# A change to a kernel

A Trainium2 kernel in raw Bass. Each change is traced through the code before it is run; then its result is given, and at the end why.

## The inputs

From the reference program:

~~~python
kernel_name = 'mk_recurrent_d2_jaxref_r8_03f8a8'
~~~

The reference program's inputs, by name, type and shape:

~~~text
L0_attn_x: float32 [8, 512, 128]
L0_attn_Wz: float32 [128, 128]
L0_attn_bz: float32 [128]
L0_attn_Wx: float32 [128, 128]
L0_attn_bx: float32 [128]
L0_attn_WB: float32 [128, 16]
L0_attn_bB: float32 [16]
L0_attn_WC: float32 [128, 16]
L0_attn_bC: float32 [16]
L0_attn_Wdt: float32 [128, 128]
L0_attn_bdt: float32 [128]
L0_attn_A_log: float32 [128, 16]
L0_attn_Wout: float32 [128, 128]
L0_attn_bout: float32 [128]
L0_ffn_router_w: float32 [8, 128]
L0_ffn_w1_w: float32 [8, 512, 128]
L0_ffn_w1_b: float32 [8, 512]
L0_ffn_w2_w: float32 [8, 128, 512]
L0_ffn_w2_b: float32 [8, 128]
L0_ffn_wg_w: float32 [8, 512, 128]
L0_ffn_wg_b: float32 [8, 512]
L1_attn_WQ: float32 [128, 128]
L1_attn_WK: float32 [128, 128]
L1_attn_WV: float32 [128, 128]
L1_ffn_w_ln1: float32 [128]
L1_ffn_Wq: float32 [128, 1024]
L1_ffn_Wkva: float32 [128, 48]
L1_ffn_Wkvb: float32 [16, 512]
L1_ffn_Wo: float32 [1024, 128]
L1_ffn_w_ln2: float32 [128]
L1_ffn_Wgate: float32 [128, 8]
L1_ffn_expert_bias: float32 [8]
L1_ffn_Wg: float32 [8, 128, 64]
L1_ffn_Wu: float32 [8, 128, 64]
L1_ffn_Wd: float32 [8, 64, 128]
L1_ffn_sWg: float32 [1, 128, 64]
L1_ffn_sWu: float32 [1, 128, 64]
L1_ffn_sWd: float32 [1, 64, 128]
~~~

## The kernel

This version passes the check below. Parts that the changes do not touch are left out, as marked.

~~~python
from contextlib import ExitStack
import numpy as np
import concourse.bass as bass
from concourse import mybir
ALU = mybir.AluOpType
ACT = mybir.ActivationFunctionType
AX = mybir.AxisListType.X
F32 = mybir.dt.float32
BF16 = mybir.dt.bfloat16
F32R = mybir.dt.float32r
U32 = mybir.dt.uint32
P = 128
B, L = 8, 512
J = L // P
NS = 16
E, FF = 8, 512
# ... lines 17 to 21 left out
MT = E * I1 // P
# ... lines 23 to 38 left out
    ("before", [P, P]), ("ones", [P, P]), ("steps", [P, T]), ("tiles", [P, NT]),
# ... lines 40 to 46 left out
LAYER0_ONLY = {"before", "ones", "steps", "tiles", "router0"}
# ... lines 48 to 51 left out
COUNTS = ("before", "ones", "steps", "tiles")
# ... lines 53 to 57 left out
def two_layers(nc, x, w, out, xs, ys):
    with ExitStack() as ctx:
        def sb(name, shape, dt=F32):
            return ctx.enter_context(nc.sbuf_tensor(name, shape, dt))
        def sems(names, scope=ctx):
            return [scope.enter_context(nc.semaphore(n)) for n in names.split()]
# ... lines 64 to 70 left out
        bank = [ctx.enter_context(nc.psum_tensor(f"bank{i}", [P, 2, L], F32)) for i in range(4)]
        def bk(i):
            return bank[i // 2][:, i % 2, :]
# ... lines 74 to 118 left out
    def link(ins):
        count[0] += 1
        ins.then_inc(sem, 1)
        eng.wait_ge(sem, count[0])
# ... lines 123 to 129 left out
def scan_tiles(nc, ctx):
    def sb(name, shape, dt=F32):
        return ctx.enter_context(nc.sbuf_tensor("sc_" + name, shape, dt))
# ... lines 133 to 139 left out
class Scan:
# ... lines 141 to 173 left out
        af, v, s, c = self.nc.scalar.activation, self.v, self.s, self.c
# ... lines 175 to 189 left out
    def decay(self, act, b, k):
# ... lines 191 to 195 left out
        for j in range(PER):
            state = PER * k + j
            last = self.nc.scalar.activation(self.v["a"][:, n % 2, j, 1:L], self.v["dt"][:, 1:L], ACT.Exp,
                                             scale=self.neg_a[:, state:state + 1])
# ... lines 200 to 246 left out
        to = v["ub"] if k >= 1 else v["y"]
# ... lines 248 to 266 left out
def route(nc, sems_of_stage, bk, c, x, xs, t):
# ... lines 268 to 271 left out
    with ExitStack() as own:
        def sb(name, shape, dt=F32):
            return own.enter_context(nc.sbuf_tensor(name, shape, dt))
# ... lines 275 to 289 left out
        slot = sb("slot", [P, T, E])
# ... lines 291 to 312 left out
        with nc.Block() as block:
            @block.sync
            def _(sp):
# ... lines 316 to 332 left out
                late = 0
# ... lines 334 to 372 left out
            def _(pe):
                mm = nc.tensor.matmul
# ... lines 375 to 381 left out
                            last = nc.tensor.transpose(bk(b % 4)[:, j * P:(j + 1) * P], rows_all[:, b * J + j, :], c["ident"][:])
# ... lines 383 to 471 left out
            def _(pool):
                link = chain_of(pool, s["pool_chain"])
                g_ = nc.gpsimd
# ... lines 475 to 609 left out
def experts0(nc, sems_of_stage, bk, c, xs, ys, t):
# ... lines 611 to 613 left out
    with ExitStack() as own:
        def sb(name, shape, dt=F32):
            return own.enter_context(nc.sbuf_tensor(name, shape, dt))
# ... lines 617 to 639 left out
        with nc.Block() as block:
            @block.sync
            def _(sp):
# ... lines 643 to 652 left out
                for m in range(NT):
                    w, half = divmod(m, 2)
# ... lines 655 to 665 left out
            def _(pe):
                mm = nc.tensor.matmul
# ... lines 668 to 673 left out
                        last = nc.tensor.transpose(bk(4)[:, i * P:(i + 1) * P], xrow[:, 2 * w + i, :], c["ident"][:])
# ... lines 675 to 737 left out
            def _(act):
# ... lines 739 to 767 left out
                def late(m):
                    at = chunk_due(m)
                    return m >= 2 and at is not None and at[1] % 2 == 0
# ... lines 771 to 844 left out
def top_two(v, dve, link, t, s, turn):
    prob, small, gates, rank, cmp_a, cmp_b, c = (t[k] for k in "prob small gates rank cmp_a cmp_b c".split())
# ... lines 847 to 861 left out
    v.tensor_tensor(gates[:], gates[:], over(2), ALU.mult).then_inc(s["gates_ready"], 1)
SLOTS = 24
WHEN = dict(
# ... lines 865 to 867 left out
    heads_a=27, heads_b=30, squares=31, roots2=31, scale2=32, turn2=33, router=35, rank=38, gates_a=38, gates_b=39, ups_a=39, ups_b=40, ups_c=41,
# ... lines 869 to 879 left out
LAST_SLOT = SLOTS * B - 1
RING = 3
HEADS_KEPT = 5
ROWS_KEPT = 3
DENS, INVERT, SPREAD, TAKE = 7, 8, 8, 11
def layer1(nc, sems_of_stage, bk, bank, c, x, ys, out, t):
# ... lines 886 to 889 left out
    with ExitStack() as own:
        def sb(name, shape, dt=F32):
            return own.enter_context(nc.sbuf_tensor(name, shape, dt))
        xt = sb("xt", [P, 3, J, P])
        xn = sb("xn", [P, ROWS_KEPT, J, P])
# ... lines 895 to 897 left out
        mean_sq, rrms2, ssq = sb("mean_sq", [P, J]), sb("rrms2", [P, J]), sb("ssq", [P, J])
        expert_out = sb("expert_out", [P, 2, J, P])
        grow0 = sb("grow0", [P, J, P])
        xr = grow0
        prob, small = sb("prob", [P, J, E]), sb("small", [P, J, 4])
        rank, gates = sb("rank", [P, J, E]), sb("gates", [P, J, E])
        srow = sb("srow", [P, 2, J, P])
        kk = sb("kk", [P, 2, L])
# ... lines 906 to 908 left out
        q_all = sb("q_all", [P, 3, 4, L], F32R)
        q_kind = sb("q_kind", [P, 3, L])
# ... lines 911 to 916 stand in the diff
        dens, recs, rec_wide = sb("dens", [P, 16]), sb("recs", [P, 16]), sb("rec_wide", [P, L])
        work_a, work_b = sb("work_a", [P, L]), sb("work_b", [P, L])
# ... lines 919 to 921 left out
        x2 = sb("x2", [P, J, P])
        hm = sb("hm", [P, MT + 1, L])
# ... lines 924 to 926 left out
        xm, xm_t, ffn = work_a, work_b, work_a
        def rows_of(tile):
            return tile[:].rearrange("p (j d) -> p j d", j=J)
        names = ("x_in moe0_ready tanh0_ready grow_ready var_ready rstd_ready rrms_ready xn_ready xnt_psum xnt_ready xr_ready xrt_psum xrt_ready "
                 "xts_in k_psum k_used kk_ready kr_ready rope_psum rope_used rope_ready lat_psum lat_ready vaug_psum vaug_ready "
                 "qk1_psum qk1_ready v1_psum v1_ready s1_psum max1_ready p1_ready pt_psum pt_ready rden1_ready av1_psum srow_ready "
# ... lines 933 to 939 stand in the diff
        rows_gathered = t["rows_gathered"]
# ... lines 941 to 943 left out
        query_groups = (((3, 0),), ((2, 0), (0, 3 * P)), ((1, 0),))
# ... lines 945 to 953 stand in the diff
                eng.wait_ge(s["rope_ready"], 2 * m + kind + 1)
# ... lines 955 to 972 left out
        def quad_due(slot, after):
            quad, rest = divmod(slot - after, 6)
            return quad if rest == 0 and 0 <= quad < 4 * B else None
        QUADS, SLOT0, SLOT1 = 4 * B, -SLOTS - 6, SLOTS * B + SLOTS + 2
        with nc.Block() as block:
            @block.sync
            def _(sp):
                def fetch_x(b):
                    if b >= 3:
                        sp.wait_ge(s["out_ready"], b - 2)
# ... lines 983 to 1020 left out
                def store(b):
                    sp.wait_ge(s["out_ready"], b + 1)
                    sp.dma_start(out[b].rearrange("(j p) d -> p j d", p=P), rows_of(ffn)).then_inc(s["stored"], 16)
                fetch_x(0)
                for slot in range(SLOT0, SLOT1):
# ... lines 1026 to 1045 left out
                    if slot == WHEN["latents0"]:
# ... lines 1047 to 1049 left out
                        spread_gates(b)
                    if (at := scan_due(slot, "fetch")) is not None:
# ... lines 1052 to 1058 stand in the diff
            def _(pe):
                mm = nc.tensor.matmul
                tr = nc.tensor.transpose
                ident = c["ident"]
                held = {}
                def claim(n, taker, count):
                    if n in held:
                        pe.wait_ge(*held[n])
                    held[n] = (taker, count)
                    return bk(n)
                def keep_clock(to, n):
                    for _ in range(n):
                        mm(to[:, 0:L], t["ident16"][:], t["mask16"][:].unsqueeze(1).to_broadcast([P, J, P]), start=True, stop=True)
                def scores(slot):
# ... lines 1073 to 1079 left out
                    if slot >= 1:
                        pe.wait_ge(s["p_ready"], slot)
# ... lines 1082 to 1138 left out
                def rows_to_t(to, rows, sem):
                    for j in range(J):
                        last = tr(to[:, j * P:(j + 1) * P], rows[:, j, :], ident[:])
                    last.then_inc(s[sem], 1)
# ... lines 1143 to 1153 left out
                def gate_part(b, n, to):
                    mm(claim(to, s["silu1_ready"], (MT + 1) * b + n + 1), c["wg1"][:, n * P:(n + 1) * P], xm_t[:],
                       start=True, stop=True).then_inc(s["g1_psum"], 1)
                def up_part(b, n, to):
                    mm(claim(to, s["hm1_ready"], (MT + 1) * b + n + 1), c["wu1"][:, n * P:(n + 1) * P], xm_t[:],
                       start=True, stop=True).then_inc(s["u1_psum"], 1)
                def down_part(b, j, to):
                    for n in range(MT + 1):
                        last = mm(to[:, j * P:(j + 1) * P], hm[:, n, j * P:(j + 1) * P], c["wd1"][:, n * P:(n + 1) * P],
                                  start=(n == 0), stop=(n == MT))
                    return last
                def heads_part(to, b, g, j):
                    return mm(to[:, j * P:(j + 1) * P], o[:, (4 * b + g) % HEADS_KEPT, j * P:(j + 1) * P], wvo[:, g, :],
                              start=(g == 0 and j == 0), stop=(g == 3 and j == J - 1))
                def last_reciprocals():
                    turned_dens = claim(6, s["den_ready"], 1)
                    wide = claim(7, s["yn_ready"], QUADS)
                    rows = o[:, (QUADS - 1) % HEADS_KEPT, :]
                    pe.wait_ge(s["o_ready"], QUADS)
# ... lines 1173 to 1186 stand in the diff
                    if 0 <= slot < SLOTS * B:
                        scores(slot)
                    if 0 <= quad < QUADS:
                        maxima(quad, j)
                    if 0 <= slot < SLOTS * B:
# ... lines 1192 to 1204 left out
                    if (at := scan_due(slot, "z")) is not None:
                        scan.project("z", claim(at[1], scan.s["sc_z"], at[0] + 1), xn_ts[:])
                    if (at := scan_due(slot, "bc")) is not None:
                        pe.wait_ge(s["xts_in"], 16 * (at[0] - SCANNED + 1))
                        scan.project("bc", claim(at[1], scan.s["sc_bc"], at[0] + 1), xn_ts[:])
                    if (at := scan_due(slot, "dt")) is not None:
# ... lines 1211 to 1223 stand in the diff
                        last.then_inc(s["att_psum"], 1)
                    if (b := due(slot, "turn_xn")) is not None:
                        to = claim(7, s["xnt_ready"], b + 1)
                        if b == 0:
                            keep_clock(to, 34)
                        pe.wait_ge(s["xn_ready"], b + 1)
                        rows_to_t(to, xn[:, b % ROWS_KEPT, :, :], "xnt_psum")
                    if (b := due(slot, "turn_xr")) is not None:
                        pe.wait_ge(s["xr_ready"], b + 1)
                        rows_to_t(claim(6, s["xrt_ready"], b + 1), xr, "xrt_psum")
                    if (b := due(slot, "turn2")) is not None:
                        to = claim(7, s["xmt_ready"], b + 1)
# ... lines 1236 to 1242 stand in the diff
                        pe.wait_ge(s["xrt_ready"], b + 1)
                        mm(claim(5, s["k_used"], b + 1), wk_kind[:, 0, :], xr_t[:], start=True, stop=True)
                        mm(claim(6, s["k_used"], b + 1), wk_kind[:, 1, :], xr_t[:], start=True, stop=True).then_inc(s["k_psum"], 1)
                    if (b := due(slot, "router")) is not None:
                        pe.wait_ge(s["xmt_ready"], b + 1)
                        to = claim(7, s["logits_used"], b + 1)
# ... lines 1249 to 1259 left out
                    if (b := due(slot, "values")) is not None:
                        if b == 0:
                            keep_clock(bk(3), 7)
                        to = claim(5, s["vaug_ready"], b + 1)
# ... lines 1264 to 1298 stand in the diff
                        to = claim(6, s["gates_t_ready"], b + 1)
                        tr(to[0:J * E, 0:P], gates[:].rearrange("p j e -> p (j e)"), ident[:]).then_inc(s["gates_psum"], 1)
                    if (b := due(slot, "qk1")) is not None:
                        pe.wait_ge(s["xnt_ready"], b + 1)
                        mm(claim(5, s["qk1_ready"], 2 * b + 1), c["wq1"][:], xn_t[:], start=True, stop=True).then_inc(s["qk1_psum"], 1)
                        mm(claim(6, s["qk1_ready"], 2 * b + 2), c["wk1"][:], xn_t[:], start=True, stop=True).then_inc(s["qk1_psum"], 1)
# ... lines 1305 to 1326 left out
                    if (b := due(slot, "average1")) is not None:
                        pe.wait_ge(s["pt_ready"], 3 * b + 3)
                        pe.wait_ge(s["v1_ready"], b + 1)
                        to = claim(5, s["srow_ready"], b + 1)
                        for i in range(J):
                            for kt in range(i + 1):
                                gk, col = {0: (0, 0), 1: (1, 0), 3: (1, 3 * P), 2: (2, 0)}[kt]
# ... lines 1334 to 1347 stand in the diff
                    if slot == LAST_SLOT:
                        to = claim(5, s["moe_ready"], B - 1)
                        pe.wait_ge(s["hm_ready"], B - 1)
                        down_part(B - 2, 0, to)
            @block.scalar
            def _(act):
                af = nc.scalar.activation
                def exponentials(slot):
# ... lines 1356 to 1361 left out
                    af(probs[:, slot % RING, :, 0:width], bank[1][:, :, 0:width], ACT.Exp, scale=0.125).then_inc(s["p_ready"], 1)
                def take_quad(quad):
                    act.wait_ge(s["av_done"], KG * (quad + 1))
                    if quad >= HEADS_KEPT:
                        act.wait_ge(s["att_psum"], (quad - HEADS_KEPT) // 4 + 1)
                    af(o[:, quad % HEADS_KEPT, :], bk(4), ACT.Copy).then_inc(s["o_ready"], 1)
                def take_maxima(quad):
# ... lines 1369 to 1371 left out
                    af(neg_max_t[:, quad % 2, :], bk(7)[0:4 * J, 0:P], ACT.Copy).then_inc(s["nmt_ready"], 1)
                def latents(b, tile):
# ... lines 1374 to 1379 left out
                    af(q_kind[:, 2, :], bk(6 + tile), ACT.Copy).then_inc(s["lat_ready"], 1)
                def silus(b, first, last_n, banks):
                    for n, at in zip(range(first, last_n), banks):
                        act.wait_ge(s["g1_psum"], (MT + 1) * b + n + 1)
                        if n == 0 and b >= 1:
                            act.wait_ge(s["moe_psum"], b)
                        af(hm[:, n, :], bk(at), ACT.Silu).then_inc(s["silu1_ready"], 1)
                for slot in range(SLOT0, SLOT1):
# ... lines 1388 to 1403 left out
                    if due(slot, "silu0") == 0:
                        for j in range(J):
                            act.wait_ge(s["moe0_parts"], j + 1)
                            af(grow0[:, j, :], expert_out[:, 0, j, :], ACT.Tanh, scale=0.5).then_inc(s["tanh0_parts"], 1)
# ... lines 1408 to 1417 stand in the diff
                        af(xn_t[:], bk(7), ACT.Copy).then_inc(s["xnt_ready"], 1)
                    if (b := due(slot, "turn_xr")) is not None:
                        act.wait_ge(s["xrt_psum"], b + 1)
                        af(xr_t[:], bk(6), ACT.Copy, scale=c["ln1"][:]).then_inc(s["xrt_ready"], 1)
                    if (b := due(slot, "turn2")) is not None:
                        act.wait_ge(s["xmt_psum"], b + 1)
                        act.wait_ge(s["ssq_ready"], b + 1)
                        af(xm_t[:], bk(7), ACT.Copy, scale=c["ln2"][:]).then_inc(s["xmt_ready"], 1)
# ... lines 1426 to 1428 left out
                    if (b := due(slot, "key")) is not None:
                        act.wait_ge(s["kk_ready"], b + 1)
                        af(kr[:, b % 2, :], kk[:, b % 2, :], ACT.Copy).then_inc(s["kr_ready"], 1)
                    if (b := due(slot, "latents0")) is not None:
                        latents(b, 0)
                    if slot == WHEN["latents0"]:
                        query_rows(act, 0, 0, 1)
                    if (b := due(slot, "latents1")) is not None:
                        latents(b, 1)
# ... lines 1438 to 1451 stand in the diff
                            act.wait_ge(s["gates_out"], 16 * b)
                        af(gates_rows, bk(6)[0:J * E, 0:P], ACT.Copy).then_inc(s["gates_t_ready"], 1)
                    if (b := due(slot, "qk1")) is not None:
                        for n, to in ((0, q1), (1, k1)):
                            act.wait_ge(s["qk1_psum"], 2 * b + n + 1)
                            af(to[:], bk(5 + n), ACT.Copy, scale=(float(P) ** -0.5 if n == 0 else 1.0)).then_inc(s["qk1_ready"], 1)
                        act.wait_ge(s["v1_psum"], b + 1)
                        af(v1[:].rearrange("p j d -> p (j d)"), bk(7), ACT.Copy).then_inc(s["v1_ready"], 1)
                    if (b := due(slot, "scores1")) is not None:
                        act.wait_ge(s["max1_ready"], b + 1)
                        act.wait_ge(q_in[1], 96 * (b + 1))
                        for g in range(KG):
                            for i, at in query_groups[g]:
                                n = (i + 1) * P
                                last = af(p1[:, g, at:at + n], bk(5 + g)[:, at:at + n], ACT.Exp, bias=neg_max1[:, i:i + 1],
                                          accum_out=den1[:, i:i + 1])
                            last.then_inc(s["p1_ready"], 1)
                    if (b := due(slot, "turn1")) is not None:
                        if b >= 2:
                            act.wait_ge(s["hm_ready"], b - 1)
                        for g in range(KG):
                            width = sum(L - kt * P for kt, _ in key_groups[g])
                            act.wait_ge(s["pt_psum"], 3 * b + g + 1)
# ... lines 1475 to 1486 stand in the diff
                                scan.load_rows(pool, SCANNED, k, what)
                    for what, ahead in ((0, 7), (1, 5)):
                        if (at := chunk_due(slot, -ahead)) is not None and at > (SCANNED, 1):
                            if at == (SCANNED, 2) and what == 0:
                                pool.wait_ge(q_in[0], 96)
                            scan.load_rows(pool, *at, what)
                    if (b := due(slot, "gather")) is not None:
                        if b == 1:
                            pool.wait_ge(s["grow_parts"], J)
# ... lines 1496 to 1503 left out
                    if (b := due(slot, "roots")) is not None:
                        pool.wait_ge(s["var_ready"], b + 1)
                        link(g_.tensor_scalar(spread2[:], mv[:, :, 1], EPS, None, ALU.add))
                        g_.tensor_tensor(rstd[:], spread2[:], t["minus_half"][:], ALU.pow).then_inc(s["rstd_ready"], 1)
# ... lines 1508 to 1511 left out
                        g_.tensor_tensor(rrms[:], spread2[:], t["minus_half"][:], ALU.pow).then_inc(s["rrms_ready"], 1)
                    if (b := due(slot, "roots2")) is not None:
                        pool.wait_ge(s["ssq_ready"], b + 1)
                        link(g_.tensor_scalar(mean_sq[:], ssq[:], 1.0 / P, EPS, ALU.mult, ALU.add))
                        g_.tensor_tensor(rrms2[:], mean_sq[:], t["minus_half"][:], ALU.pow).then_inc(s["rrms2_ready"], 1)
            @block.vector
            def _(dve):
# ... lines 1519 to 1527 left out
                    v.scalar_tensor_tensor(grow0[:, j, :], grow0[:, j, :], 1.0, expert_out[:, 0, j, :], ALU.add, ALU.mult).then_inc(s["grow_parts"], 1)
# ... lines 1529 to 1534 left out
                def reduce_maxima(quad, j):
# ... lines 1536 to 1542 left out
                    last.then_inc(s["max_used"], 1)
                def rope(b, tile):
# ... lines 1545 to 1556 left out
                    v.tensor_tensor(q_kind[:, 1, :], bk(5), sin_q[:], ALU.mult)
                    v.tensor_tensor(turned[:, 1, :], bk(6), cos_q[:], ALU.mult).then_inc(s["rope_used"], 1)
# ... lines 1559 to 1564 stand in the diff
                    v.tensor_tensor(hm[:, n, :], bk(at), hm[:, n, :], ALU.mult).then_inc(s["hm1_ready"], 1)
                scan.finish(dve, SCANNED - 1, bk(2))
                for slot in range(SLOT0, SLOT1):
                    quad, j = divmod(slot + LEAD, 6)
                    if 0 <= quad < QUADS:
# ... lines 1570 to 1582 left out
                    if (at := scan_due(slot, "gate")) is not None:
                        scan.gate(dve, at[0])
# ... lines 1585 to 1593 stand in the diff
                        dve.wait_ge(s["x_in"], 16)
                        for j in range(J):
# ... lines 1596 to 1613 left out
                    if (b := due(slot, "end0")) is not None and b >= 1:
                        dve.wait_ge(s["tanh0_ready"], b)
                        v.scalar_tensor_tensor(grow0[:], grow0[:], 1.0, expert_out[:, 0, :, :], ALU.add, ALU.mult).then_inc(s["grow_ready"], 1)
                        dve.wait_ge(s["grow_ready"], b)
                        dve.wait_ge(scan.s["sc_rows"], b + 1)
                        link(v.scalar_tensor_tensor(grow0[:], t["scan"]["rows"][:, b % 3, :, :], 0.5, grow0[:], ALU.mult, ALU.mult))
                        dve.wait_ge(s["x_in"], 16 * (b + 1))
                        link(v.tensor_tensor(xt[:, b % 3, :, :], xt[:, b % 3, :, :], grow0[:], ALU.add))
                        for j in range(J):
                            last = v.bn_stats(stats[:, j, :], xt[:, b % 3, j, :])
                        link(last)
# ... lines 1625 to 1633 stand in the diff
                            dve.wait_ge(s["x2_ready"], b - ROWS_KEPT + 1)
                        for j in range(J):
                            last = v.tensor_scalar(xn[:, b % ROWS_KEPT, j, :], xt[:, b % 3, j, :], mv[:, j, 0:1], rstd[:, j:j + 1],
                                                   ALU.subtract, ALU.mult)
                        last.then_inc(s["xn_ready"], 1)
                    if (b := due(slot, "scale")) is not None:
                        dve.wait_ge(s["xn_ready"], b + 1)
                        dve.wait_ge(s["rrms_ready"], b + 1)
                        v.tensor_tensor(xr[:], xn[:, b % ROWS_KEPT, :, :], rrms[:].unsqueeze(2).to_broadcast([P, J, P]), ALU.mult).then_inc(s["xr_ready"], 1)
# ... lines 1643 to 1651 stand in the diff
                            dve.wait_ge(s["rope_ready"], 4 * b)
                        v.tensor_tensor(kk[:, b % 2, :], bk(5), cos_k[:], ALU.mult)
                        v.scalar_tensor_tensor(turned[:, 0, :], bk(6), c["one_row"][:], sin_k[:], ALU.add, ALU.mult).then_inc(s["k_used"], 1)
                        dve.wait_ge(s["k_used"], b + 1)
                        v.tensor_tensor(kk[:, b % 2, :], kk[:, b % 2, :], turned[:, 0, :], ALU.add).then_inc(s["kk_ready"], 1)
                    if (b := due(slot, "router")) is not None:
                        dve.wait_ge(s["logits_psum"], b + 1)
                        v.tensor_tensor(prob[:], bk(7).rearrange("p (j e) -> p j e", j=J)[:, :, 0:E],
                                        c["bias1"][:].unsqueeze(1).to_broadcast([P, J, E]), ALU.add).then_inc(s["logits_used"], 1)
# ... lines 1661 to 1666 left out
                    if (b := due(slot, "rank")) is not None:
                        if b >= 1:
# ... lines 1669 to 1681 stand in the diff
                            dve.wait_ge(s["s1_psum"], 3 * b + g + 1)
# ... lines 1683 to 1694 stand in the diff
                        v.tensor_tensor(hm[:, 0:MT, :], hm[:, 0:MT, :], gate_wide[:], ALU.mult).then_inc(s["hm_ready"], 1)
                    if (at := scan_due(slot, "make_dt")) is not None:
# ... lines 1697 to 1699 left out
                    if (b := due(slot, "turn1")) is not None:
                        dve.wait_ge(s["p1_ready"], 3 * b + 3)
# ... lines 1702 to 1712 stand in the diff
                        dve.wait_ge(s["rden1_ready"], b + 1)
                        if b >= 2:
                            dve.wait_ge(s["out_ready"], b - 1)
                        v.tensor_tensor(srow[:, b % 2, :, :], bk(5).rearrange("p (j d) -> p j d", j=J),
                                        rden1[:].unsqueeze(2).to_broadcast([P, J, P]), ALU.mult).then_inc(s["srow_ready"], 1)
                    if (quad := quad_due(slot, INVERT)) is not None and quad < QUADS - 1:
                        dve.wait_ge(s["dens_in"], 16 * (quad + 1))
# ... lines 1720 to 1728 stand in the diff
    lane = rows % 64
    freq = (1.0 / np.float32(100000.0) ** (np.arange(0, ROPE, 2, dtype=np.float32) / np.float32(ROPE))).astype(np.float32)
# ... lines 1731 to 1813 left out
~~~

## The check

Each version is built for the chip and then run in the instruction-level simulator with its race detector on. The run must end, and the outputs must be finite and agree with the reference within bounds. A version can fail by a data race, a semaphore race, a deadlock, NaN or inf, wrong values, a read of memory that it has not written, or a refusal by the build. The simulator fills memory that was never written with NaN and refuses most reads of bytes that still belong to an earlier tile. The race detector takes semaphore waits and drains, with what follows from them, as order. Queue order serves between TensorE's matmuls and transposes, except in the row-tile case below; on another engine it does not order a compute instruction's write after an earlier compute instruction's read, whatever the distance. It also counts as data races, when nothing orders them, two engines on one PSUM bank and 32-partition quadrant, reads included; two matmuls from different row tiles of one tiling mode into one bank and quadrant; and two Pool instructions in which different Q7 cores both read or both write the same 16 partitions, the cores being counted from each operand's start partition. A wait on an engine's compute instruction covers its earlier compute instructions. Most reads of SBUF or PSUM bytes last written under another tensor's name are refused, padding included.

## Change 1, to the kernel above

~~~diff
--- before.py
+++ after.py
@@ -911,6 +911,7 @@
         neg_max = sb("neg_max", [P, 2, 4, J])
         turned_rows = sb("turned_rows", [32 + J * E, 2, P])
         neg_max_t, gates_t = turned_rows[0:4 * J, :, :], kk[32:32 + E, 0, :]
+        pick_two = kk[32:32 + E, 1, :]
         gates_rows = turned_rows[32:32 + J * E, 0, :]
         probs = sb("probs", [P, RING, 2, L])
         o = sb("o", [P, HEADS_KEPT, L])
@@ -933,7 +934,7 @@
                  "wide_psum den_psum den_ready rec_psum max_psum max_used nmt_psum nmt_ready st_psum p_ready av_done o_ready dens_in recip_ready rec_out rec_in yn_ready "
                  "att_psum x2_ready ssq_ready rrms2_ready xm_ready xmt_psum xmt_ready logits_psum logits_used shifted exp_ready gates_ready "
                  "gates_psum gates_t_ready gates_out gates_in g1_psum silu1_ready u1_psum hm1_ready hm_ready moe_psum moe_ready tanh_ready "
-                 "out_ready stored dve_chain pool_chain moe0_parts tanh0_parts grow_parts")
+                 "out_ready stored dve_chain pool_chain moe0_parts tanh0_parts grow_parts pick_ready")
         s = dict(zip(names.split(), sems_of_stage(" ".join("l1_" + n for n in names.split()), own, taken)))
         max_in = sems_of_stage("l1_max_in0 l1_max_in1", own, taken)
         q_in = sems_of_stage("l1_q_in0 l1_q_in1", own, taken)
@@ -945,9 +946,13 @@
         def due(slot, what):
             b, rest = divmod(slot - WHEN[what], SLOTS)
             return b if rest == 0 and 0 <= b < B else None
-        def late(slot, what):
-            b = due(slot - 3, what)
+        def late(slot, what, by=3):
+            b = due(slot - by, what)
             return b if b == B - 2 else b if (b := due(slot, what)) != B - 2 else None
+        def x2_of(b):
+            return x2[:] if b < B - 1 else xn[:, b % ROWS_KEPT, :, :]
+        def xm_of(b):
+            return rows_of(xm) if b < B - 1 else grow0[:]
         def query_rows(eng, b, tile, kind):
             m = 2 * b + tile
             if kind < 2:
@@ -1052,7 +1057,7 @@
                         fetch_turned(at[0])
                     if (at := scan_due(slot, "store")) is not None:
                         scan.store_bc(sp, at[0])
-                    if (b := late(slot, "result")) is not None:
+                    if (b := late(slot, "result", 8)) is not None:
                         store(b)
                 sp.wait_ge(s["stored"], 16 * B)
             @block.tensor
@@ -1173,14 +1178,52 @@
                     for j in range(J):
                         last = mm(turned_dens[:, 4 * j:4 * j + 4], rows[:, j * P:(j + 1) * P], ident[:, LAT:P:32], start=True, stop=True)
                     last.then_inc(s["den_psum"], 1)
-                    down_part(B - 2, 2, bk(5))
+                    pe.wait_ge(s["yn_ready"], QUADS - 2)
+                    for j in range(J):
+                        for g in range(2):
+                            heads_part(bk(2), B - 1, g, j)
                     pe.wait_ge(s["den_ready"], 1)
                     for j in range(J):
                         for h in range(4):
                             last = mm(wide[32 * h:32 * h + 32, j * P:(j + 1) * P], prob[:, j, h:h + 1].to_broadcast([P, 32]), ident[:],
                                       start=True, stop=True)
                     last.then_inc(s["rec_psum"], 1)
+                    for g in range(2, 4):
+                        pe.wait_ge(s["yn_ready"], QUADS - 3 + g)
+                        for j in range(J):
+                            last = heads_part(bk(2), B - 1, g, j)
+                    last.then_inc(s["att_psum"], 1)
+                    down_part(B - 2, 2, bk(5))
                     down_part(B - 2, 3, bk(5)).then_inc(s["moe_psum"], 1)
+                def last_experts():
+                    b = B - 1
+                    pe.wait_ge(s["max_used"], 6 * QUADS)
+                    for n, to in enumerate((7, 5, 6, 4, 1)):
+                        gate_part(b, n, to)
+                    up_part(b, 0, 0)
+                    pe.wait_ge(s["x2_ready"], B)
+                    up_part(b, 1, 2)
+                    pe.wait_ge(s["gates_ready"], B)
+                    for j in range(J):
+                        last = tr(bk(3)[0:E, j * P:(j + 1) * P], gates[:, j, :], ident[:])
+                    last.then_inc(s["gates_psum"], 1)
+                    for n, to in ((2, 7), (3, 5), (4, 6)):
+                        up_part(b, n, to)
+                    pe.wait_ge(s["gates_t_ready"], B)
+                    pe.wait_ge(s["pick_ready"], 1)
+                    for n, to in enumerate((4, 1, 0, 2)):
+                        mm(claim(to, s["hm_ready"], B + n), pick_two[:, n * P:(n + 1) * P], gates_t, start=True, stop=True).then_inc(s["wide_psum"], 1)
+                def last_down():
+                    b = B - 1
+                    to = claim(5, s["moe_ready"], B)
+                    pe.wait_ge(s["hm1_ready"], (MT + 1) * B)
+                    for n in (MT, 0, 1, 2, 3):
+                        if n < MT:
+                            pe.wait_ge(s["hm_ready"], B + n)
+                        for j in range(J):
+                            last = mm(to[:, j * P:(j + 1) * P], hm[:, n, j * P:(j + 1) * P], c["wd1"][:, n * P:(n + 1) * P],
+                                      start=(n == MT and j == 0), stop=(n == MT - 1 and j == J - 1))
+                    last.then_inc(s["moe_psum"], 1)
                 scan.project_out(pe, SCANNED - 1, bk(2))
                 for slot in range(SLOT0, SLOT1):
                     quad, j = divmod(slot + LEAD, 6)
@@ -1211,13 +1254,13 @@
                         scan.project("dt", claim(at[1], scan.s["sc_dtr"], at[0] + 1), xn_ts[:])
                     if (at := scan_due(slot, "x")) is not None:
                         scan.project("x", claim(at[1], scan.s["sc_u"], at[0] + 1), xn_ts[:])
-                    if (b := due(slot, "heads_a")) is not None:
+                    if (b := due(slot, "heads_a")) is not None and b < B - 1:
                         to = claim(5, s["x2_ready"], b + 1)
                         pe.wait_ge(s["yn_ready"], 4 * b + 3)
                         for j in range(J):
                             for g in range(3):
                                 heads_part(to, b, g, j)
-                    if (b := due(slot, "heads_b")) is not None:
+                    if (b := due(slot, "heads_b")) is not None and b < B - 1:
                         pe.wait_ge(s["yn_ready"], 4 * (b + 1))
                         for j in range(J):
                             last = heads_part(bk(5), b, 3, j)
@@ -1236,7 +1279,7 @@
                         if b == B - 1:
                             keep_clock(to, 16)
                         pe.wait_ge(s["xm_ready"], b + 1)
-                        rows_to_t(to, rows_of(xm), "xmt_psum")
+                        rows_to_t(to, xm_of(b), "xmt_psum")
                     if (b := due(slot, "key")) is not None:
                         if b == 0:
                             keep_clock(bk(3), 3)
@@ -1264,35 +1307,22 @@
                         for j in range(J):
                             last = mm(to[:, j * P:(j + 1) * P], xr_t[:, j * P:(j + 1) * P], c["wlat"][:].unsqueeze(1).to_broadcast([P, P // LAT, LAT]), start=True, stop=True)
                         last.then_inc(s["vaug_psum"], 1)
-                    if (b := due(slot, "gates_a")) is not None:
+                    if due(slot, "gates_a") == B - 1:
+                        last_experts()
+                    elif (b := due(slot, "gates_a")) is not None:
                         gate_part(b, 0, 7)
                         gate_part(b, 1, 5)
                         gate_part(b, 2, 6)
-                    if (b := due(slot, "gates_b")) is not None:
+                    if (b := due(slot, "gates_b")) is not None and b < B - 1:
                         gate_part(b, 3, 7)
                         gate_part(b, 4, 5)
-                        if b == B - 1:
-                            pe.wait_ge(s["gates_ready"], B)
-                            pe.wait_ge(s["p_ready"], SLOTS * B)
-                            for j in range(J):
-                                last = tr(bank[1][0:E, 1, j * P:(j + 1) * P], gates[:, j, :], ident[:])
-                            last.then_inc(s["gates_psum"], 1)
-                    if (b := due(slot, "ups_a")) is not None:
+                    if (b := due(slot, "ups_a")) is not None and b < B - 1:
                         up_part(b, 0, 6)
-                    if (b := due(slot, "ups_b")) is not None:
-                        if b == B - 1:
-                            pe.wait_ge(s["gates_t_ready"], B)
-                            pe.wait_ge(s["max_used"], 6 * QUADS)
-                            for n in range(MT):
-                                for half in range(2):
-                                    e = 32 + 2 * n + half
-                                    last = mm(bank[n // 2][64 * half:64 * half + 64, n % 2, :], ident[32:32 + E, e:e + 1].to_broadcast([E, 64]),
-                                              gates_t, start=True, stop=True)
-                            last.then_inc(s["wide_psum"], 1)
+                    if (b := due(slot, "ups_b")) is not None and b < B - 1:
                         up_part(b, 1, 5)
                         up_part(b, 2, 6)
                         up_part(b, 3, 7)
-                    if (b := due(slot, "ups_c")) is not None:
+                    if (b := due(slot, "ups_c")) is not None and b < B - 1:
                         up_part(b, 4, 5)
                     if (b := due(slot, "turn_gates")) is not None and b < B - 1:
                         pe.wait_ge(s["gates_ready"], b + 1)
@@ -1334,14 +1364,14 @@
                                 last = mm(to[:, i * P:(i + 1) * P], p1_t[:, gk, col + (i - kt) * P:col + (i - kt + 1) * P], v1[:, kt, :],
                                           start=(kt == 0), stop=(kt == i))
                         last.then_inc(s["av1_psum"], 1)
-                    if (b := due(slot, "down_a")) is not None and b != B - 2:
+                    if due(slot, "down_a") == B - 1:
+                        last_down()
+                    elif (b := due(slot, "down_a")) is not None and b != B - 2:
                         to = claim(5, s["moe_ready"], b + 1)
-                        if b == B - 1:
-                            keep_clock(to, 4)
                         pe.wait_ge(s["hm_ready"], b + 1)
                         for j in range(J // 2):
                             down_part(b, j, to)
-                    if (b := due(slot, "down_b")) is not None and b != B - 2:
+                    if (b := due(slot, "down_b")) is not None and b < B - 2:
                         for j in range(J // 2, J):
                             last = down_part(b, j, bk(5))
                         last.then_inc(s["moe_psum"], 1)
@@ -1408,10 +1438,11 @@
                     elif (b := due(slot, "silu0")) is not None:
                         act.wait_ge(s["moe0_ready"], b)
                         af(grow0[:], expert_out[:, 0, :, :], ACT.Tanh, scale=0.5).then_inc(s["tanh0_ready"], 1)
-                    if (b := due(slot, "squares")) is not None:
+                    if slot == LAST_SLOT + 2 or ((b := due(slot, "squares")) is not None and b < B - 1):
+                        b = B - 1 if slot == LAST_SLOT + 2 else b
                         act.wait_ge(s["x2_ready"], b + 1)
                         for j in range(J):
-                            last = af(work_b[:, j * P:(j + 1) * P], x2[:, j, :], ACT.Square, accum_out=ssq[:, j:j + 1])
+                            last = af(work_b[:, j * P:(j + 1) * P], x2_of(b)[:, j, :], ACT.Square, accum_out=ssq[:, j:j + 1])
                         last.then_inc(s["ssq_ready"], 1)
                     if (b := due(slot, "turn_xn")) is not None:
                         act.wait_ge(s["xnt_psum"], b + 1)
@@ -1438,14 +1469,14 @@
                     if (b := due(slot, "values")) is not None:
                         act.wait_ge(s["vaug_psum"], b + 1)
                         af(vaug[:, b % 2, :, 0:LAT], bk(5).rearrange("p (j f) -> p j f", j=J)[:, :, 0:LAT], ACT.Copy).then_inc(s["vaug_ready"], 1)
-                    if (b := due(slot, "gates_a")) is not None:
+                    if due(slot, "gates_a") == B - 1:
+                        silus(B - 1, 0, 5, (7, 5, 6, 4, 1))
+                        act.wait_ge(s["gates_psum"], B)
+                        af(gates_t, bk(3)[0:E, :], ACT.Copy).then_inc(s["gates_t_ready"], 1)
+                    elif (b := due(slot, "gates_a")) is not None:
                         silus(b, 0, 3, (7, 5, 6))
-                    if (b := due(slot, "gates_b")) is not None:
+                    if (b := due(slot, "gates_b")) is not None and b < B - 1:
                         silus(b, 3, 5, (7, 5))
-                        if b == B - 1:
-                            act.wait_ge(s["gates_psum"], B)
-                            act.wait_ge(s["gates_out"], 16 * (B - 1))
-                            af(gates_t, bank[1][0:E, 1, :], ACT.Copy).then_inc(s["gates_t_ready"], 1)
                     if (b := due(slot, "turn_gates")) is not None and b < B - 1:
                         act.wait_ge(s["gates_psum"], b + 1)
                         if b >= 1:
@@ -1475,12 +1506,19 @@
                             af(p1_t[:, g, 0:width], bk(5 + g)[:, 0:width], ACT.Copy).then_inc(s["pt_ready"], 1)
                     if (b := late(slot, "final")) is not None:
                         act.wait_ge(s["moe_ready"], b + 1)
-                        af(ffn[:], x2[:].rearrange("p j d -> p (j d)"), ACT.Tanh, scale=0.5).then_inc(s["tanh_ready"], 1)
+                        if b == B - 1:
+                            act.wait_ge(s["stored"], 16 * b)
+                        af(rows_of(ffn), x2_of(b), ACT.Tanh, scale=0.5).then_inc(s["tanh_ready"], 1)
             @block.gpsimd
             def _(pool):
                 link = chain_of(pool, s["pool_chain"])
                 g_ = nc.gpsimd
                 for slot in range(SLOT0, SLOT1):
+                    if slot == LAST_SLOT + 1:
+                        pool.wait_ge(s["p_ready"], SLOTS * B)
+                        g_.tensor_copy(pick_two.rearrange("e (n w) -> e n w", n=E),
+                                       c["ident"][32:32 + E, 32:32 + E].unsqueeze(2).to_broadcast([E, E, 64])).then_inc(s["pick_ready"], 1)
+                        pool.wait_ge(s["pick_ready"], 1)
                     if slot == SCAN_START - 7:
                         for k in range(2):
                             for what in range(2):
@@ -1559,6 +1597,12 @@
                     dve.wait_ge(s["rope_used"], 2 * b + tile + 1)
                     v.tensor_tensor(q_kind[:, 0, :], q_kind[:, 0, :], turned[:, 0, :], ALU.subtract).then_inc(s["rope_ready"], 1)
                     v.tensor_tensor(q_kind[:, 1, :], q_kind[:, 1, :], turned[:, 1, :], ALU.add).then_inc(s["rope_ready"], 1)
+                def take_heads(quad):
+                    dve.wait_ge(s["rec_in"], 16 * (quad + 1))
+                    v.tensor_tensor(o[:, quad % HEADS_KEPT, :], o[:, quad % HEADS_KEPT, :], rec_wide[:], ALU.mult).then_inc(s["yn_ready"], 1)
+                def add_heads(b, at):
+                    dve.wait_ge(s["att_psum"], b + 1)
+                    v.tensor_tensor(x2_of(b), xn[:, b % ROWS_KEPT, :, :], bk(at).rearrange("p (j d) -> p j d", j=J), ALU.add).then_inc(s["x2_ready"], 1)
                 def hidden(b, n, at):
                     dve.wait_ge(s["u1_psum"], (MT + 1) * b + n + 1)
                     dve.wait_ge(s["silu1_ready"], (MT + 1) * b + n + 1)
@@ -1585,9 +1629,11 @@
                     if slot == LAST_SLOT + 1:
                         dve.wait_ge(s["den_psum"], 1)
                         v.reciprocal(prob[:, :, 0:4], bk(6)[:, 0:4 * J].rearrange("p (j h) -> p j h", j=J)).then_inc(s["den_ready"], 1)
+                        take_heads(QUADS - 2)
                         dve.wait_ge(s["rec_psum"], 1)
                         rows = o[:, (QUADS - 1) % HEADS_KEPT, :]
                         v.tensor_tensor(rows, rows, bk(7), ALU.mult).then_inc(s["yn_ready"], 1)
+                        add_heads(B - 1, 2)
                     if (at := scan_due(slot, "out")) is not None:
                         scan.finish(dve, at[0], bk(at[1]))
                     if due(slot, "combine") == 0:
@@ -1625,9 +1671,8 @@
                         for j in range(J):
                             last = v.bn_aggr(mv[:, j, :], stats[:, j, :])
                         last.then_inc(s["var_ready"], 1)
-                    if (b := due(slot, "heads_b")) is not None:
-                        dve.wait_ge(s["att_psum"], b + 1)
-                        v.tensor_tensor(x2[:], xn[:, b % ROWS_KEPT, :, :], bk(5).rearrange("p (j d) -> p j d", j=J), ALU.add).then_inc(s["x2_ready"], 1)
+                    if (b := due(slot, "heads_b")) is not None and b < B - 1:
+                        add_heads(b, 5)
                     if (b := due(slot, "norm")) is not None:
                         dve.wait_ge(s["rstd_ready"], b + 1)
                         if b >= ROWS_KEPT:
@@ -1643,9 +1688,9 @@
                     if (b := due(slot, "scale2")) is not None:
                         dve.wait_ge(s["x2_ready"], b + 1)
                         dve.wait_ge(s["rrms2_ready"], b + 1)
-                        if b >= 1:
+                        if 1 <= b < B - 1:
                             dve.wait_ge(s["stored"], 16 * b)
-                        v.tensor_tensor(rows_of(xm), x2[:], rrms2[:].unsqueeze(2).to_broadcast([P, J, P]), ALU.mult).then_inc(s["xm_ready"], 1)
+                        v.tensor_tensor(xm_of(b), x2_of(b), rrms2[:].unsqueeze(2).to_broadcast([P, J, P]), ALU.mult).then_inc(s["xm_ready"], 1)
                     if (b := due(slot, "key")) is not None:
                         dve.wait_ge(s["k_psum"], b + 1)
                         if b >= 1:
@@ -1669,13 +1714,20 @@
                             dve.wait_ge(s["gates_psum"], b)
                         dve.wait_ge(s["rope_ready"], 4 * min(b + 3, B))
                         top_two(v, dve, link, dict(prob=prob, small=small, rank=rank, gates=gates, cmp_a=cmp_a, cmp_b=cmp_b, c=c), s, b)
-                    if (b := due(slot, "ups_a")) is not None:
+                    if due(slot, "ups_a") == B - 1:
+                        for n, at in enumerate((0, 2, 7, 5, 6)):
+                            hidden(B - 1, n, at)
+                        for n, at in enumerate((4, 1, 0, 2)):
+                            dve.wait_ge(s["wide_psum"], n + 1)
+                            dve.wait_ge(s["hm1_ready"], (MT + 1) * (B - 1) + n + 1)
+                            v.tensor_tensor(hm[:, n, :], bk(at), hm[:, n, :], ALU.mult).then_inc(s["hm_ready"], 1)
+                    elif (b := due(slot, "ups_a")) is not None:
                         hidden(b, 0, 6)
-                    if (b := due(slot, "ups_b")) is not None:
+                    if (b := due(slot, "ups_b")) is not None and b < B - 1:
                         hidden(b, 1, 5)
                         hidden(b, 2, 6)
                         hidden(b, 3, 7)
-                    if (b := due(slot, "ups_c")) is not None:
+                    if (b := due(slot, "ups_c")) is not None and b < B - 1:
                         hidden(b, 4, 5)
                     if (b := due(slot, "scores1")) is not None:
                         for g in range(KG):
@@ -1683,12 +1735,6 @@
                             for i, at in query_groups[g]:
                                 last = v.tensor_reduce(neg_max1[:, i:i + 1], bk(5 + g)[:, at:at + (i + 1) * P], AX, ALU.max, negate=True)
                         last.then_inc(s["max1_ready"], 1)
-                    if slot == WHEN["gate_hidden"] + SLOTS * (B - 1):
-                        dve.wait_ge(s["wide_psum"], 1)
-                        dve.wait_ge(s["hm1_ready"], (MT + 1) * B)
-                        for n in range(MT):
-                            last = v.tensor_tensor(hm[:, n, :], bank[n // 2][:, n % 2, :], hm[:, n, :], ALU.mult)
-                        last.then_inc(s["hm_ready"], 1)
                     if (b := due(slot, "gate_hidden")) is not None and b < B - 1:
                         dve.wait_ge(s["gates_in"], 32 * (b + 1))
                         dve.wait_ge(s["hm1_ready"], (MT + 1) * (b + 1))
@@ -1702,11 +1748,12 @@
                         v.reciprocal(rden1[:], den1[:]).then_inc(s["rden1_ready"], 1)
                     if (b := late(slot, "down_b")) is not None:
                         dve.wait_ge(s["moe_psum"], b + 1)
-                        v.tensor_tensor(x2[:], x2[:], bk(5).rearrange("p (j d) -> p j d", j=J), ALU.add).then_inc(s["moe_ready"], 1)
-                    if (b := late(slot, "result")) is not None:
+                        v.tensor_tensor(x2_of(b), x2_of(b), bk(5).rearrange("p (j d) -> p j d", j=J), ALU.add).then_inc(s["moe_ready"], 1)
+                    if (b := late(slot, "result", 8)) is not None:
+                        dve.wait_ge(s["moe_ready"], b + 1)
+                        link(v.scalar_tensor_tensor(srow[:, b % 2, :, :], srow[:, b % 2, :, :], 0.5, x2_of(b), ALU.mult, ALU.mult))
                         dve.wait_ge(s["tanh_ready"], b + 1)
-                        link(v.scalar_tensor_tensor(rows_of(ffn), rows_of(ffn), 1.0, x2[:], ALU.add, ALU.mult))
-                        link(v.scalar_tensor_tensor(rows_of(ffn), srow[:, b % 2, :, :], 0.5, rows_of(ffn), ALU.mult, ALU.mult))
+                        link(v.scalar_tensor_tensor(rows_of(ffn), rows_of(ffn), 1.0, srow[:, b % 2, :, :], ALU.add, ALU.mult))
                         v.tensor_tensor(rows_of(ffn), rows_of(ffn), xt[:, b % 3, :, :], ALU.add).then_inc(s["out_ready"], 1)
                     if (b := due(slot, "average1")) is not None:
                         dve.wait_ge(s["av1_psum"], b + 1)
@@ -1720,9 +1767,8 @@
                         if quad >= 1:
                             dve.wait_ge(s["rec_out"], 16 * quad)
                         v.reciprocal(recs[:], dens[:]).then_inc(s["recip_ready"], 1)
-                    if (quad := quad_due(slot, TAKE)) is not None and quad < QUADS - 1:
-                        dve.wait_ge(s["rec_in"], 16 * (quad + 1))
-                        v.tensor_tensor(o[:, quad % HEADS_KEPT, :], o[:, quad % HEADS_KEPT, :], rec_wide[:], ALU.mult).then_inc(s["yn_ready"], 1)
+                    if (quad := quad_due(slot, TAKE)) is not None and quad < QUADS - 2:
+                        take_heads(quad)
         nc.all_engine_barrier(sems_to_clear=span(taken))
 def shape_tables():
     rows = np.arange(P)
~~~

### Trace

1. Hunks in order.
 - `pick_two` names `kk[32:40,1,:]`, and a semaphore `pick_ready` is added.
 - `late` gains `by`. `x2_of(7)` is `xn[:,1]` and `xm_of(7)` is `grow0`.
 - SP stores batch 6 eight slots late.
 - PE: `last_reciprocals` takes the last heads in bank 2, `last_experts` and `last_down` are new, and the old b=7 branches go.
 - ACT: squares of b=7 move to slot 193, silus of b=7 use banks 7,5,6,4,1, and `final` gains a `stored` wait.
 - Pool builds `pick_two` at slot 192.
 - DVE: quad 30 and `add_heads(7,2)` move to slot 192, hidden and gating are done at `ups_a`, and `result` multiplies `srow` first.

2. Names and shapes. B=8, J=4, MT=4, QUADS=32, LAST_SLOT=191. `pick_two` is [8,512], viewed as [8,8,64]. Its source `ident[32:40,32:40]` is broadcast to [8,8,64]. Row e is one at columns 64e..64e+63, so slice n selects experts 2n and 2n+1, the same spread as the removed pairs. lhsT [8,128] and rhs `gates_t` [8,512] both start at partition 32, and the output is one 2 KiB bank. The Pool operands are SBUF only. `pick_two` and `gates_t` keep the tensor name `kk`, and the store precedes the read through `pe.wait_ge(s["pick_ready"], 1)`.

3. Could Pool overwrite `kk[:,1]` while it is live? Its last uses are PE's scores of b=7, and before them `af(kr[:, b % 2, :], kk[:, b % 2, :], ...)` for b=7 on ACT. Pool waits `p_ready` 192, an ACT instruction that waits `st_psum` 192 and so follows those scores, and that is issued after that key copy if the key of batch 7 lies before slot 191, as the scores that use it require. ACT had itself waited `kk_ready`. Closed. `gates_t` takes half 0, last used for b=6. The dropped `gates_out` wait guarded `gates_rows` in `turned_rows`, which is other memory.

4. Slot 192, DVE against PE. PE has waited `o_ready` 32 and sends `den_psum`, then waits `yn_ready` 30. `quad < QUADS - 2` gives quads 0..29 by slot 6*29+11=185, so 30 is reached and quads 28, 29 (g=0,1) are ready. DVE gives `den_ready`, then `take_heads(30)` makes 31. PE sends `rec_psum`, and DVE makes 32. PE waits 31 for g=2 and 32 for g=3, then `att_psum` becomes 8. DVE's `add_heads(7,2)` waits 8. No wait depends on a later one.

5. Is bank 2 free for these heads? ACT read banks 2 and 3 in `exponentials`. The removed `p_ready` wait is covered: `pe.wait_ge(s["o_ready"], QUADS)` waits on ACT's take of quad 31, whose averages need the last probabilities, so every exponential is earlier on ACT. The transpose into bank 3 later rests on the same wait. The flags: start only at g=0,j=0 clears the bank's bits. j=1..3 then find clear bits and overwrite, and g=1..3 add. This agrees with the Trainium skill's PSUM page on zero regions.

6. `x2_of(7)` is added in place on `xn[:,1]`. Its PE reader (`turn_xn` b=7) comes before `att_psum`, and the other reader, `scale`, is on DVE itself, followed by `xr_ready` to PE and so also covered by that wait. Squares at slot 193 wait `x2_ready` 8. They write `work_b` (`xm_t`), last read by PE's ups of b=6 at slot 185, before `att_psum` 8. `ssq` of b=6 was read by Pool, covered through `rrms2_ready` and DVE. Lines 1388 to 1403, where `take_quad` is called, are not printed; they precede squares in a slot.

7. `grow0` as xm: DVE writes it at slot 32+168=200. PE's last `xr` read is older than `att_psum`, and ACT's tanh into it was consumed by DVE long before. PE reads it after `xm_ready` 8. `stored` is no longer needed there, as work_a is not written. Then `final` writes work_a: `act.wait_ge(s["stored"], 16 * b)` asks 112, seven stores. Store 6 follows `out_ready` 7 from the delayed `result`, which does not depend on batch 7's tanh. No cycle.

8. `last_experts`, slot 38+168=206. The waits on banks are:
 - 7: `logits_used` 8; 5: `moe_ready` 7; 6: `den_ready` 1.
 - 4: taken by ACT, covered by `o_ready` 32.
 - 1 and 0: `max_used` 192=6*32; 2: `x2_ready` 8.

 Gates n=0..4 go to 7,5,6,4,1, as in `silus`. Ups n=0..4 go to 0,2,7,5,6, as in `hidden`. Claims for ups 2,3,4 wait `silu1_ready` 36,37,38. ACT does all five silus before waiting `gates_psum`, so PE is not blocked on it. `gates_ready` 8 comes from DVE at slot 206, before its slot 207 block.

9. The spread: banks 4,1 wait `silu1_ready` 39,40; banks 0,2 wait `hm1_ready` 36,37. DVE performs hidden 0..4 before waiting `wide_psum` 1..4. Each multiplication waits `hm1_ready` 36+n for its own earlier write. `hm_ready` was 7 and becomes 8..11, exactly B+n. The K=8 row tile at 32 writes banks whose consumers were awaited, so the row-tile exception to queue order is closed by semaphores.

10. `last_down` claims 5 on `hm1_ready` 39 and waits 40. n=4 is read ungated, as before. j=0 clears bank 5's bits, later j overwrite, and n=0..3 accumulate after `hm_ready` 8..11. `moe_psum` goes from 7 to 8, which DVE's `down_b` for b=7 awaits. `hm` reuse by silu is held by `moe_psum` 7.

11. `down_part(B - 2, 2..3)` moved after `att_psum`. `moe_psum` 7 already came after `den_ready`, issued in the same DVE block, so the late `down_b` still stands after it. Bank 5 was claimed at slot 191.

12. `result`: is `srow` written before it is read? `average1` writes it on DVE, and the read now precedes the first link. `moe_ready` b+1 is a DVE instruction, and its wait covers an earlier `average1`. WHEN for `average1` is left out. Its wait `out_ready` b-1 lets it run while the previous batch is unfinished, which fits a place before `down_b`. The link then orders `srow` before the ffn product. The algebra (0.5*srow*x2)*(1+tanh)+xt equals the old one.

13. Batch 6 delayed to +8: `x2` is not rewritten by batch 7, and `srow` half 0 and `xt[:,0]` have no later writer. Its three uses on SP and DVE use the same `by=8`; `final` keeps 3 and waits `moe_ready` 7. `gates_psum` totals 7+1=8 and `gates_t_ready` likewise.

14. Weighing: no fault is found in the printed lines. The riskiest new access is PE's write of bank 2 for the last heads, closed by `pe.wait_ge(s["o_ready"], QUADS)`. The residue is the hidden slot of `average1`. The forecast is a pass.

Verdict before the run: it passes the check (chance of passing: 83 in 100).

### Result

The version passed the check. It also gave the right result on a Trainium2 chip.

## Why change 1 passed

A near version failed with a data race:

~~~text
RaceCondition: Single-core race (core 0)
WRITE(work_a) without proper synchronization with prior op READ(work_a) that updates l1_stored to 112, but this WRITE only waited on l1_stored >= 96. The prior op is SDMA packets on HWDGE queue of SP (qSPDynamicHW) engines 0,1,2,3,4,5,6,7,8,9,10,11,12,13,14,15 (#467 on engine 0).
Prior Instruction I-7047 :  SP DMACopy wait:S[l1_out_ready]>=7 out=[dt.float32@out_set+393216:[[128, 128], [16384, 4], [1, 128]]] in=[dt.float32@work_a_set:[[512, 128], [128, 4], [1, 128]]] queue=qSPDynamicHW mode=Copy oob_is_err=True cce_op=AluOpType.bypass single_packet=False ant_dge_precooked=True  update:S[l1_stored]+=16
[cut]
~~~

From that version to this one:

~~~diff
--- before.py
+++ after.py
@@ -1507,4 +1507,6 @@
                     if (b := late(slot, "final")) is not None:
                         act.wait_ge(s["moe_ready"], b + 1)
+                        if b == B - 1:
+                            act.wait_ge(s["stored"], 16 * b)
                         af(rows_of(ffn), x2_of(b), ACT.Tanh, scale=0.5).then_inc(s["tanh_ready"], 1)
             @block.gpsimd
~~~

The place most easily broken is `work_a`, which is `xm`, `xm_t`'s partner and `ffn` at once. In the passing kernel DVE's `scale2` for batch 7 wrote `work_a` after waiting `stored` 16*7 = 112, and the batch-7 tanh followed that write. Change 1 puts batch 7's xm in `grow0` (`xm_of`) and narrows the wait to `1 <= b < B - 1`. The first write to `work_a` after the store of batch 6 is then ACT's tanh in `final`, while that store may still be reading the buffer. `if b == B - 1: act.wait_ge(s["stored"], 16 * b)` restores the 112.

The near version lacks just those two lines. Its message names the prior read: the SP copy waiting `l1_out_ready` >= 7, the store of batch 6, which brings `l1_stored` to 112. The write had only >= 96, likely inherited from `scale2` of batch 6 (16*6). The writer's line is cut; the tanh is the likely one, as only its wait differs.

The rule comes from the message, and the Trainium skill's DMA page agrees that the completion semaphore at its full count is the order available. No cycle arises: store 6 needs `out_ready` 7 from batch 6's `result`, which needs nothing from batch 7's tanh.

The trace in hindsight. The forecast was right. Step 7 decided it: it saw that `scale2` no longer writes `work_a` and that `final` asks for 112, seven stores; the near run confirms that wait is needed. Step 14 ranked bank 2 as riskiest, while the known failure sat at step 7's line.

Step 13 is false in "Its three uses on SP and DVE use the same `by=8`": there are two, the SP store and DVE's `result`.

Steps 3, 5, 6 and 12 lean on left-out lines: the place of the key copy, the last averages, the `take_quad` calls and the slot of `average1`. The pass settles the `average1` doubt for the checker, and the separate chip run gave the right result.

To carry over. When a change moves one user of a shared buffer elsewhere and drops its wait on a DMA store, find the next writer of the old buffer and check that it is still ordered after that store, for example by waiting for that store's full count itself or by inheriting such a wait from another engine.
